# A change to a kernel

A Trainium2 kernel in raw Bass. Each change is traced through the code before it is run; then its result is given, and at the end why.

## The inputs

From the reference program:

~~~python
kernel_name = 'mk_xattn_ffn_d2_seqx_r4_8c0225'
~~~

The reference program's inputs, by name, type and shape:

~~~text
x: float32 [8, 256, 512]
ctx_512: float32 [8, 256, 128]
L0_xattn_Wq: float32 [512, 512]
L0_xattn_Wkv_expand: float32 [1024, 128]
L0_xattn_Wout: float32 [512, 512]
L0_ffn_W1: float32 [2048, 512]
L0_ffn_W2: float32 [512, 2048]
L1_xattn_Wq: float32 [2048, 512]
L1_xattn_w_kc_q: float32 [16, 128, 384]
L1_xattn_w_kc_kv: float32 [16, 128, 128]
L1_xattn_W_qr: float32 [16, 384, 64]
L1_xattn_W_kr: float32 [16, 128, 64]
L1_xattn_Wo: float32 [512, 2048]
L1_ffn_router_w: float32 [8, 512]
L1_ffn_down_w: float32 [8, 16, 512]
L1_ffn_up_w: float32 [8, 512, 16]
~~~

## The kernel

This version passes the check below. Parts that the changes do not touch are left out, as marked.

~~~python
from contextlib import ExitStack
import concourse.bass as bass
from concourse import mybir
F32 = mybir.dt.float32
F32R = mybir.dt.float32r
BF16 = mybir.dt.bfloat16
U32 = mybir.dt.uint32
ALU = mybir.AluOpType
ACT = mybir.ActivationFunctionType
AX = mybir.AxisListType
P = 128
B, S, D = 8, 256, 512
TPB = S // P
TILES = B * TPB
DC = D // P
CTX = 128
DMA = 16
# ... lines 18 to 20 left out
F = 2048
FC = F // P
MAGIC = 1.5 * 2.0 ** 23
# ... lines 24 to 28 left out
    last = None
# ... lines 30 to 32 left out
        last = pe.matmul(out, lh, rh, start=False, stop=stop and n == len(pairs) - 1)
# ... lines 34 to 36 left out
class Memory:
# ... lines 38 to 44 left out
    def sb(self, name, shape, dt=F32):
        return self.stack.enter_context(self.nc.sbuf_tensor(f"{self.phase}_{name}", shape, dt))
    def ps(self, name, shape, dt=F32):
        return self.stack.enter_context(self.nc.psum_tensor(f"{self.phase}_{name}", shape, dt))
    def sem(self, name):
        return self.stack.enter_context(self.nc.semaphore(f"{self.phase}_{name}"))
# ... lines 51 to 59 left out
def tile_stats(dve, x_tile, stats, mean_var):
    dve.bn_stats(stats, x_tile)
    dve.drain()
    return dve.bn_aggr(mean_var, stats)
def inverse_deviations(nc, phase, mv, rstd, loads=(), scale=1.0):
    with Memory(nc, phase) as m:
# ... lines 66 to 68 left out
        var_ready, dev_ready = m.sem("var_ready"), m.sem("dev_ready")
        with m.block() as block:
            @block.sync
            def _(sp):
                for dst, src, arrived in loads:
                    sp.dma_start(dst, src).then_inc(arrived, DMA)
            @block.vector
            def _(dve):
                dve.tensor_scalar(var[:, :], mv[:, :, 1], EPS, None, ALU.add).then_inc(var_ready, 1)
                dve.wait_ge(dev_ready, 1)
                dve.reciprocal(rstd[:, :], dev[:, :])
                dve.drain()
                dve.tensor_tensor(sq[:, :], rstd[:, :], rstd[:, :], ALU.mult)
                dve.drain()
                dve.tensor_tensor(sq[:, :], sq[:, :], var[:, :], ALU.mult)
                dve.drain()
                dve.tensor_scalar(sq[:, :], sq[:, :], -0.5 * scale, 1.5 * scale, ALU.mult, ALU.add)
                dve.drain()
# ... lines 87 to 113 left out
def layer0_attention(nc, io, X, mv, rstd, ident, identb, store, w1_raw, w1_in):
    SCALE = float(HD0) ** -0.5
    with Memory(nc, "a") as m:
# ... lines 117 to 120 left out
        with Memory(nc, "aw") as w:
# ... lines 122 to 126 left out
            x_in, w_in, c_in = [w.sem(f"x_in{g}") for g in range(TILES // 4)], [w.sem(f"w_in{i}") for i in range(3)], w.sem("c_in")
            split_hi = w.sem("split_hi")
            XG = 4
            with w.block() as block:
                @block.sync
                def _(sp):
                    sp.dma_start(raws[0], io["wq0"].rearrange("(c p) n -> p c n", p=P)).then_inc(w_in[0], DMA)
                    sp.dma_start(raws[1], io["wkv0"]).then_inc(w_in[1], DMA)
                    sp.dma_start(raws[2], io["wo0"].rearrange("(c p) n -> p c n", p=P)).then_inc(w_in[2], DMA)
                    sp.dma_start(identf[:, :], io["ident"]).then_inc(c_in, DMA)
                    sp.dma_start(maskf[:, :], io["mask"]).then_inc(c_in, DMA)
                @block.gpsimd
                def _(pool):
                    pool.wait_ge(c_in, 2 * DMA)
# ... lines 141 to 143 left out
                def _(act):
                    for g in range(TILES // XG):
                        act.dma_start(X[:, XG * g:XG * g + XG, :],
                                      io["x"].rearrange("(t p) d -> p t d", p=P)[:, XG * g:XG * g + XG, :]
                                      ).then_inc(x_in[g], DMA)
                    for i, hi in enumerate((wq_h, wkv_h, wo_h)):
                        act.wait_ge(w_in[i], DMA)
                        act.activation(hi[:], raws[i], ACT.Copy).then_inc(split_hi, 1)
                @block.vector
                def _(dve):
                    los = ((wq_h, wq_l), (wkv_h, wkv_l), (wo_h, wo_l))
                    for g in range(TILES // XG):
                        dve.wait_ge(x_in[g], DMA)
# ... lines 157 to 162 left out
                    dve.drain()
# ... lines 164 to 181 left out
        ctx_in, ctx_hi, ctx_lo = m.sem("ctx_in"), m.sem("ctx_hi"), m.sem("ctx_lo")
        y_ready, y_turned, y_hi, y_lo = (m.sem(n) for n in ("y_ready", "y_turned", "y_hi", "y_lo"))
        projected, proj_hi, proj_lo = m.sem("projected"), m.sem("proj_hi"), m.sem("proj_lo")
        valued, v_moved = m.sem("valued"), m.sem("v_moved")
        scored, maxed, exped, inverted, normed = (m.sem(n) for n in ("scored", "maxed", "exped", "inverted", "normed"))
        p_turned, k0_copied, k1_copied = m.sem("p_turned"), m.sem("k0_copied"), m.sem("k1_copied")
        weighted, c_hi, c_lo = m.sem("weighted"), m.sem("c_hi"), m.sem("c_lo")
        put_out, added = m.sem("put_out"), m.sem("added")
# ... lines 190 to 193 left out
        with m.block() as block:
            @block.sync
            def _(sp):
                for b in range(B):
                    if b > 0:
                        sp.wait_ge(ctx_lo, b)
                    sp.dma_start(ctx_raw[:, :], io["ctxT"][:, b * S:(b + 1) * S]).then_inc(ctx_in, DMA)
            @block.tensor
            def _(pe):
                def take_bank(piece):
                    if piece in held_by:
# ... lines 205 to 214 left out
                        elif kind == "out":
                            pe.wait_ge(added, b * TPB + i + 1)
# ... lines 217 to 221 left out
                def scores(b, i):
# ... lines 223 to 233 left out
                    for h in range(4):
                        pe.matmul(s[:, h, 0:P], identb[:, :], maskb[:, :], start=False, stop=False)
                        last = pe.matmul(s[:, h, 2 * P:3 * P], identb[:, :], maskb[:, :], start=False, stop=True)
                    last.then_inc(scored, 1)
                def turn_y(b, i, out):
                    pe.wait_ge(y_ready, b * TPB + i + 1)
                    for c in range(DC):
                        last = pe.transpose(out[:, c * P:(c + 1) * P], y[:, i, c * P:(c + 1) * P], ident[:, :])
                    last.then_inc(y_turned, 1)
                def project(b, i, out):
# ... lines 244 to 248 left out
                    products(pe, out[:, 0:S], [(wq_h[:, c, cols], wq_l[:, c, cols], h[:, c, :], l[:, c, :])
                                               for c in range(DC)])
                    products(pe, out[:, S:2 * S], [(wkv_h[:, cols], wkv_l[:, cols], ch[:, :], cl[:, :])]).then_inc(projected, 1)
                def values(b, i, out):
                    pe.wait_ge(ctx_lo, b + 1)
                    tok = slice(i * P, (i + 1) * P)
                    products(pe, out[:, :], [(cT_h[b % 2][:, tok], cT_l[b % 2][:, tok], wkv_h[:, D:2 * D], wkv_l[:, D:2 * D])]
# ... lines 256 to 308 left out
            def _(act):
                act.dma_start(w1_raw, io["w1"].rearrange("(c p) n -> p c n", p=P)).then_inc(w1_in, DMA)
                def split_context(b):
                    if not b < B:
                        return
                    act.wait_ge(ctx_in, (b + 1) * DMA)
# ... lines 315 to 317 left out
                    act.activation(cT_h[b % 2][:, :], ctx_raw[:, :], ACT.Copy).then_inc(ctx_hi, 1)
                def split_y(b, i):
# ... lines 320 to 323 left out
                    act.activation(yT_h[b % 2][:, :, i * P:(i + 1) * P], out[:, :].rearrange("p (c t) -> p c t", c=DC),
                                   ACT.Copy).then_inc(y_hi, 1)
                def split_proj(b, i):
# ... lines 327 to 330 left out
                    act.activation(qk_h[:, :, i, :], out[:, :].rearrange("p (a t) -> p a t", a=2), ACT.Copy).then_inc(proj_hi, 1)
# ... lines 332 to 343 left out
                def copy_probs(b, i):
                    if not 0 <= b:
                        return
                    for pair, kind in enumerate(("TY", "TZ")):
                        act.wait_ge(p_turned, 3 * (b * 4 + i) + pair + 1)
                        act.activation(pT[:, 2 * pair:2 * pair + 2, 0:S],
                                       work[bank_of[kind, b, i]][:, :].rearrange("p (h t) -> p h t", h=2), ACT.Copy
                                       ).then_inc(k0_copied, 1)
                def split_c(b, i):
# ... lines 353 to 355 left out
                    act.activation(c_h[:, i, :], work[bank_of["pv", b, i]][:, 0:S], ACT.Copy).then_inc(c_hi, 1)
# ... lines 357 to 407 left out
            def _(pool):
                def normalise_y(b, i):
# ... lines 410 to 414 left out
                    pool.tensor_scalar(y[:, i, :], X[:, tile, :], mv[:, tile, 0:1], rstd[:, tile:tile + 1],
                                       ALU.subtract, ALU.mult).then_inc(y_ready, 1)
                def normalise(b, i):
                    for pair in range(2):
                        pool.wait_ge(inverted, 2 * (b * 4 + i) + pair + 1)
                        for q in range(2):
                            p = probs[i % 2][:, 2 * pair:2 * pair + 2, q * P:(2 * q + 1) * P]
                            last = pool.tensor_tensor(p, p, inv[:, pair, q, :].unsqueeze(2).broadcast_to([P, 2, (q + 1) * P]),
                                                      ALU.mult)
# ... lines 424 to 437 left out
            def _(dve):
# ... lines 439 to 443 left out
                def split_y(b, i):
# ... lines 445 to 448 left out
                    dve.tensor_tensor(yT_l[b % 2][:, :, tok], out[:, :].rearrange("p (c t) -> p c t", c=DC),
# ... lines 450 to 490 left out
                def add_output(b, i):
                    if not 0 <= b:
                        return
                    dve.wait_ge(put_out, b * TPB + i + 1)
                    xt = X[:, b * TPB + i, :]
                    dve.tensor_tensor(xt, xt, work[bank_of["out", b, i]][:, :], ALU.add).then_inc(added, 1)
                def new_stats(b):
                    if not 0 <= b:
                        return
                    dve.drain()
                    for i in range(TPB):
                        dve.bn_stats(stats[:, i, :], X[:, b * TPB + i, :])
                    dve.drain()
                    for i in range(TPB):
                        dve.bn_aggr(mv[:, b * TPB + i, :], stats[:, i, :])
# ... lines 506 to 513 left out
                for b in range(B):
# ... lines 515 to 539 left out
                    add_output(b - 1, 0)
# ... lines 541 to 547 left out
                    add_output(b - 1, 1)
                    new_stats(b - 1)
# ... lines 550 to 554 left out
                    maxima(b, 3, 1)
                    split_y(b + 2, 1)
                    move_values(b + 1, 1)
                    split_c(b, 1)
                    invert(b, 3, 0)
                invert(B - 1, 3, 1)
                copy_probs(B - 1, 2)
                split_c(B - 1, 2)
                copy_probs(B - 1, 3)
                split_c(B - 1, 3)
                add_output(B - 1, 0)
                add_output(B - 1, 1)
                new_stats(B - 1)
CH = 4
def quantise_weights(nc, w1_raw, w2_raw, w1, w2, mean, w1_in, w2_in):
    with Memory(nc, "bw") as w:
        raw, dst = ([a.rearrange("p c n -> p (c n)").rearrange("p (c n) -> p c n", c=CH) for a in pair]
                    for pair in ((w1_raw, w2_raw), (w1, w2)))
        part, total = w.sb("part", [P, 2, CH]), w.sb("total", [P, 2])
        ones, scale = w.sb("ones", [P, P]), w.sb("scale", [P, 2])
        all_sums = w.ps("all_sums", [P, 2])
        ones_ready = w.sem("ones_ready")
        act_summed, summed, crossed, rounded = w.sem("act_summed"), w.sem("summed"), w.sem("crossed"), w.sem("rounded")
        with w.block() as block:
            @block.gpsimd
            def _(pool):
                pool.memset(ones[:, :], 1.0).then_inc(ones_ready, 1)
            def arrived(eng, i):
                if i == 0:
                    eng.wait_ge(w1_in, DMA)
                else:
                    eng.wait_ge(w2_in, CH * DMA)
            @block.tensor
            def _(pe):
                pe.wait_ge(ones_ready, 1)
                for i in range(2):
                    pe.wait_ge(summed, i + 1)
                    pe.matmul(all_sums[:, i:i + 1], ones[:, :], total[:, i:i + 1], start=True, stop=True).then_inc(crossed, 1)
            @block.vector
            def _(dve):
                def sums(i):
                    arrived(dve, i)
                    for c in range(CH // 2):
                        dve.tensor_reduce(part[:, i, c:c + 1], raw[i][:, c, :], AX.X, ALU.add, apply_absolute_value=True)
                    dve.drain()
                    dve.wait_ge(act_summed, i + 1)
                    dve.tensor_reduce(total[:, i:i + 1], part[:, i, :], AX.X, ALU.add).then_inc(summed, 1)
                    dve.wait_ge(crossed, i + 1)
                    dve.tensor_scalar(mean[:, i:i + 1], all_sums[:, i:i + 1], 1.0 / (F * D), 1e-5, ALU.mult, ALU.max)
                    dve.drain()
                    dve.reciprocal(scale[:, i:i + 1], mean[:, i:i + 1])
                    dve.drain()
                for i in range(2):
                    sums(i)
                    for c in range(CH):
                        dve.tensor_scalar(raw[i][:, c, :], raw[i][:, c, :], scale[:, i:i + 1], 1.0, ALU.mult, ALU.min)
                        dve.drain()
                        dve.tensor_scalar(raw[i][:, c, :], raw[i][:, c, :], -1.0, MAGIC, ALU.max, ALU.add).then_inc(rounded, 1)
            @block.scalar
            def _(act):
                for i in range(2):
                    arrived(act, i)
                    for c in range(CH // 2, CH):
                        last = act.activation(dst[i][:, c, :], raw[i][:, c, :], ACT.Abs, accum_out=part[:, i, c:c + 1])
                    last.then_inc(act_summed, 1)
                    for c in range(CH):
                        act.wait_ge(rounded, i * CH + c + 1)
                        act.activation(dst[i][:, c, :], raw[i][:, c, :], ACT.Copy, bias=-MAGIC)
def layer0_feed_forward(nc, io, X, mv, rstd, identb, store, w1_raw, w1_in, ahead, ahead_in):
    with Memory(nc, "b") as m:
        w2_raw = store.place("w2_raw", 8, [P, FC, D])
        w1, w2 = store.place("w1", 18, [P, DC, F], BF16), store.place("w2", 22, [P, FC, D], BF16)
        mean = m.sb("mean", [P, 2])
        w2_in = m.sem("w2_in")
        w2_chunks = io["w2"].rearrange("(k c p) n -> k p c n", p=P, k=CH)
        inverse_deviations(nc, "bs", mv, rstd, [(w2_raw[:, c * FC // CH:(c + 1) * FC // CH, :], w2_chunks[c], w2_in)
                                                for c in range(CH)])
# ... lines 632 to 655 stand in the diff
        def after(eng, sem, n):
            if n > 0:
                eng.wait_ge(sem, n)
# ... lines 659 to 712 stand in the diff
                        act.activation(hr[:, :], h[1 - par][:, :], ACT.Copy, scale=q_scale[:, 1:2], bias=MAGIC
                                       ).then_inc(h_rounded, 1)
                    if has(t, 2):
                        for n in range(2):
                            act.wait_ge(upped, 2 * t + n + 5)
# ... lines 718 to 726 stand in the diff
                for t in range(TILES):
                    after(pool, x_quant, t - 1)
                    pool.tensor_scalar(y[t % 2][:, :], X[:, t, :], mv[:, t, 0:1], rstd[:, t:t + 1], ALU.subtract, ALU.mult
                                       ).then_inc(y_ready, 1)
            @block.vector
            def _(dve):
                def scales(i):
                    dve.drain()
                    dve.tensor_scalar(unit[:, i:i + 1], amax[:, i:i + 1], 1e-5, 1.0 / 127.0, ALU.max, ALU.mult)
                    dve.drain()
                    return dve.reciprocal(q_scale[:, i:i + 1], unit[:, i:i + 1])
# ... lines 738 to 752 stand in the diff
                    dve.tensor_scalar(s1[:, par:par + 1], unit[:, 0:1], mean[:, 0:1], None, ALU.mult)
                    dve.drain()
                    dve.tensor_scalar(yr[:, :], y[par][:, :], q_scale[:, 0:1], MAGIC, ALU.mult, ALU.add)
                    dve.drain()
# ... lines 757 to 769 stand in the diff
                        quantise_tokens(t + 3, 1 - par)
                    if has(t, 1):
# ... lines 772 to 783 stand in the diff
        midT = w.sb("midT", [P, PAIRS, P])
        mid = w.sb("mid", [P, H1, R1])
        AT = w.sb("AT", [P, PAIRS, D])
        banks = [w.ps(f"bank{i}", [P, D]) for i in range(4)]
        turned = [w.ps(f"turned{i}", [P, D]) for i in range(4)]
        midT_made, midT_moved, mid_made, mid_moved = w.sem("midT_made"), w.sem("midT_moved"), w.sem("mid_made"), w.sem("mid_moved")
        AT_made, AT_moved, A_made, A_hi, A_lo = (
            w.sem("AT_made"), w.sem("AT_moved"), w.sem("A_made"), w.sem("A_hi"), w.sem("A_lo"))
        PB = D // P
        with w.block() as block:
            @block.sync
            def _(sp):
                for dst, src, arrived in loads[0]:
                    sp.dma_start(dst, src).then_inc(arrived, DMA)
                sp.wait_ge(midT_made, 2)
                for dst, src, arrived in loads[1]:
                    sp.dma_start(dst, src).then_inc(arrived, DMA)
            @block.tensor
            def _(pe):
                pe.wait_ge(ahead_in, 4 * DMA)
                for p in range(PAIRS):
                    out = banks[p // PB][:, p % PB * P:(p % PB + 1) * P]
                    for c in range(3):
                        for i in range(2):
                            last = pe.matmul(out[i * R1:(i + 1) * R1, :], wqr[:, 2 * p + i, c, :], kcq[:, 2 * p + i, c, :],
                                             start=c == 0, stop=c == 2, tile_position=(0, i * R1))
                    if p % PB == PB - 1:
                        last.then_inc(midT_made, 1)
                for g in range(2):
                    pe.wait_ge(midT_moved, g + 1)
                    for p in range(g * PB, (g + 1) * PB):
                        last = pe.transpose(turned[g][:, p % PB * P:(p % PB + 1) * P], midT[:, p, :], ident[:, :])
                    last.then_inc(mid_made, 1)
                for p in range(PAIRS):
                    pe.wait_ge(mid_moved, p // PB + 1)
                    if p >= 2:
                        pe.wait_ge(AT_moved, p - 1)
                    for i in range(2):
                        last = pe.matmul(banks[2 + p % 2][i * R1:(i + 1) * R1, :], mid[:, 2 * p + i, :], wq[:, 2 * p + i, :],
                                         start=True, stop=True, tile_position=(0, i * R1))
                    last.then_inc(AT_made, 1)
                for n in range(2 * DC):
                    g, c = n // DC, n % DC
                    pe.wait_ge(AT_moved, (g + 1) * PB)
                    if n >= 2:
                        pe.wait_ge(A_lo, n - 1)
                    for p in range(g * PB, (g + 1) * PB):
                        last = pe.transpose(turned[2 + n % 2][:, p % PB * P:(p % PB + 1) * P], AT[:, p, c * P:(c + 1) * P],
                                            ident[:, :])
                    last.then_inc(A_made, 1)
            @block.scalar
            def _(act):
                for g in range(2):
                    act.wait_ge(midT_made, g + 1)
                    act.activation(midT[:, g * PB:(g + 1) * PB, :], banks[g][:, :].rearrange("p (h r) -> p h r", h=PB),
                                   ACT.Copy).then_inc(midT_moved, 1)
                for g in range(2):
                    act.wait_ge(mid_made, g + 1)
                    act.activation(mid[:, 2 * g * PB:2 * (g + 1) * PB, :], turned[g][:, :].rearrange("p (h r) -> p h r", r=R1),
                                   ACT.Copy).then_inc(mid_moved, 1)
                for p in range(PAIRS):
                    act.wait_ge(AT_made, p + 1)
                    act.activation(AT[:, p, :], banks[2 + p % 2][:, :], ACT.Copy).then_inc(AT_moved, 1)
                for n in range(2 * DC):
                    act.wait_ge(A_made, n + 1)
                    act.activation(A_h[:, n % DC, n // DC * D:(n // DC + 1) * D], turned[2 + n % 2][:, :], ACT.Copy
                                   ).then_inc(A_hi, 1)
            @block.vector
            def _(dve):
                for n in range(2 * DC):
                    cols = slice(n // DC * D, (n // DC + 1) * D)
                    dve.wait_ge(A_hi, n + 1)
                    dve.tensor_tensor(A_l[:, n % DC, cols], turned[2 + n % 2][:, :], f32(A_h[:, n % DC, cols]),
                                      ALU.subtract).then_inc(A_lo, 1)
def value_weights(nc, io, kr_h, kr_l, VO_h, VO_l, kckv, wo, wo_in, rope_first):
    with Memory(nc, "cv") as w:
        kr = w.sb("kr", [P, H1 * R1])
        banks = [w.ps(f"bank{i}", [P, D]) for i in range(4)]
        kr_in, made, split_hi, split_lo, kr_hi = (
            w.sem("kr_in"), w.sem("made"), w.sem("split_hi"), w.sem("split_lo"), w.sem("kr_hi"))
        with w.block() as block:
            @block.sync
            def _(sp):
                sp.dma_start(kr[:], io["kr"]).then_inc(kr_in, DMA)
# ... lines 868 to 871 left out
            def _(pe):
                pe.wait_ge(wo_in, DMA)
                for h in range(H1):
                    if h >= 4:
                        pe.wait_ge(split_lo, h - 3)
                    pe.matmul(banks[h % 4][:, :], kckv[:, h, :], wo[:, h, :], start=True, stop=True).then_inc(made, 1)
            @block.scalar
            def _(act):
                act.wait_ge(kr_in, DMA)
                act.activation(kr_h[:, :], kr[:, :], ACT.Copy).then_inc(kr_hi, 1)
                for h in range(H1):
                    act.wait_ge(made, h + 1)
                    act.activation(VO_h[:, h, :], banks[h % 4][:, :], ACT.Copy).then_inc(split_hi, 1)
# ... lines 885 to 892 left out
def layer1_attention(nc, io, X, mv, rstd, ident, store, ahead, ahead_in, expert_raw, expert_in):
    with Memory(nc, "c") as m:
        A_h, A_l = (store.place(name, at, [P, DC, H1 * R1], F32R) for name, at in (("A_h", 18), ("A_l", 22)))
        VO_h, VO_l = (store.place(name, at, [P, H1, D], F32R) for name, at in (("VO_h", 0), ("VO_l", 8)))
        wo, wo_in = store.place("wo1", 8, [P, H1, D]), m.sem("wo_in")
# ... lines 898 to 903 left out
        table_in, ctx_in, kv_ready = m.sem("table_in"), m.sem("ctx_in"), m.sem("kv_ready")
        def make_rope(pool, b, par):
            pool.wait_ge(ctx_in, (b + 1) * DMA)
            pool.tensor_tensor(ctx_raw[:], ctx_raw[:], table[:], ALU.mult)
            pool.drain()
            pool.tensor_tensor(ctx_sum[:], ctx_raw[:, 0:2, :], ctx_raw[:, 2:4, :], ALU.add)
            pool.drain()
            pool.tensor_copy(kv_h[par][:], ctx_sum[:])
            pool.drain()
            pool.tensor_tensor(kv_l[par][:], ctx_sum[:], f32(kv_h[par][:]), ALU.subtract).then_inc(kv_ready, 1)
        def rope_first(pool):
            pool.wait_ge(table_in, DMA)
            make_rope(pool, 0, 0)
        first_context = io["ctx1"][0:1, :, :, :].rearrange("b p a s -> p (b a) s")
        score_weights(nc, A_h, A_l, ahead, ahead_in, ident,
                      (((table[:], io["table"], table_in), (ctx_raw[:], first_context, ctx_in)),
                       ((wo, io["wo1"].rearrange("(h k) n -> k h n", k=P), wo_in),)))
        value_weights(nc, io, kr_h, kr_l, VO_h, VO_l, ahead[3], wo, wo_in, rope_first)
        inverse_deviations(nc, "cs", mv, rstd)
        y = m.sb("y", [P, TPB, D])
        yT_h, yT_l = m.sb("yT_h", [P, DC, S], F32R), m.sb("yT_l", [P, DC, S], F32R)
# ... lines 925 to 931 left out
        score = [m.ps(f"score{i}", [P, 2, S]) for i in range(2)]
        turn = [m.ps(f"turn{i}", [P, 2 * S]) for i in range(2)]
        bank_a, bank_b = m.ps("bank_a", [P, D]), m.ps("bank_b", [P, D])
        acc = [m.ps(f"acc{i}", [P, D]) for i in range(TPB)]
        y_ready = m.sem("y_ready")
        a_made, a_hi, a_free = m.sem("a_made"), m.sem("a_hi"), m.sem("a_free")
        b_made, b_hi, b_free = m.sem("b_made"), m.sem("b_hi"), m.sem("b_free")
        scored, maxed, exped, normed = m.sem("scored"), m.sem("maxed"), m.sem("exped"), m.sem("normed")
        turned, turn_hi, turn_lo = m.sem("turned"), m.sem("turn_hi"), m.sem("turn_lo")
        outed, added = m.sem("outed"), m.sem("added")
# ... lines 942 to 946 left out
        def b_no(b, slot, what, last=False):
# ... lines 948 to 960 left out
        with m.block() as block:
            @block.sync
            def _(sp):
                for dst, name in zip(expert_raw, ("wd", "wu", "iota")):
                    src = io[name].rearrange("(c p) n -> p c n", p=P) if name == "wd" else io[name]
                    sp.dma_start(dst[:], src).then_inc(expert_in, DMA)
                with sp.Fori(1, B) as b:
                    sp.wait_ge(kv_ready, b)
                    sp.dma_start(ctx_raw[:], io["ctx1"][bass.ds(b, 1), :, :, :].rearrange("b p a s -> p (b a) s")
                                 ).then_inc(ctx_in, DMA)
            @block.gpsimd
            def _(pool):
                def rope(b, par):
                    if not isinstance(b, int) or b >= 2:
                        pool.wait_ge(b_made, b_no(b - 1, 0, "pv") + 1)
                    make_rope(pool, b, par)
# ... lines 977 to 981 left out
            def _(pe):
                def transpose_y(b, t):
                    bank, made = ((bank_a, a_made), (bank_b, b_made))[t]
                    pe.wait_ge(y_ready, b * TPB + t + 1)
                    for c in range(DC):
                        last = pe.transpose(bank[:, c * P:(c + 1) * P], y[:, t, c * P:(c + 1) * P], ident[:, :])
                    last.then_inc(made, 1)
                def project(par, p, n):
                    pe.wait_ge(a_free, n)
                    cols = slice(p * P, (p + 1) * P)
                    products(pe, bank_a[:, 0:S], [(A_h[:, c, cols], A_l[:, c, cols], yT_h[:, c, :], yT_l[:, c, :])
                                                  for c in range(DC)])
                    products(pe, bank_a[:, S:2 * S], [(kr_h[:, cols], kr_l[:, cols], kv_h[par][:, 1, :], kv_l[par][:, 1, :])]
# ... lines 995 to 1007 left out
                def transpose_probs(s, p):
                    pe.wait_ge(normed, s + 1)
                    for k in range(2):
                        if not first(s):
                            pe.wait_ge(turn_lo, 2 * s - 1 + k)
                        for hq in range(4):
                            last = pe.transpose(turn[k][:, hq * P:(hq + 1) * P], probs[p % 2][:, hq, k * P:(k + 1) * P], ident[:, :])
                        last.then_inc(turned, 1)
                def attend(s, par, n):
                    pe.wait_ge(b_free, n)
                    for k in range(2):
                        pe.wait_ge(turn_lo, 2 * s + k + 1)
                        kv = slice(k * P, (k + 1) * P)
                        pe.matmul(bank_b[:, :], kv_l[par][:, 0, kv], pT_h[:, k, :], start=k == 0, stop=False)
                        pe.matmul(bank_b[:, :], kv_h[par][:, 0, kv], pT_l[:, k, :], start=False, stop=False)
                        last = pe.matmul(bank_b[:, :], kv_h[par][:, 0, kv], pT_h[:, k, :], start=False, stop=k == 1)
                    last.then_inc(b_made, 1)
                def project_out(b, p, n_pv, tiles=range(TPB)):
                    pe.wait_ge(b_free, n_pv + 1)
                    if p == 0 and not first(b):
                        pe.wait_ge(added, b * TPB)
# ... lines 1029 to 1035 left out
                def slots(b, par, is_first, is_last):
                    for p in range(PAIRS):
# ... lines 1038 to 1047 left out
                        if p < LASTP:
                            project(par, p + 1, a_no(b, p, "proj"))
# ... lines 1050 to 1053 left out
                        if p == LASTP and not is_last:
                            pe.wait_ge(b_free, b_no(b, p, "lnt") + 1)
                            pe.wait_ge(kv_ready, b + 2)
                            project(1 - par, 0, a_no(b, p, "proj"))
                            project_out(b, p - 2, b_no(b, p - 1, "pv"), range(1, TPB))
                        if p > 0 or not is_first:
                            attend(s - 1, par if p > 0 else 1 - par, b_no(b, p, "pv", is_last))
# ... lines 1061 to 1072 left out
            def _(act):
                def split_y(t, n):
                    bank, made, hi = ((bank_a, a_made, a_hi), (bank_b, b_made, b_hi))[t]
                    act.wait_ge(made, n + 1)
                    act.activation(yT_h[:, :, t * P:(t + 1) * P], bank[:, :].rearrange("p (c t) -> p c t", c=DC), ACT.Copy
                                   ).then_inc(hi, 1)
                def split_proj(n):
                    act.wait_ge(a_made, n + 1)
                    act.activation(qk_h[:, :], bank_a[:, :], ACT.Copy).then_inc(a_hi, 1)
                def split_context(n):
                    act.wait_ge(b_made, n + 1)
                    act.activation(c_h[:, :], bank_b[:, :], ACT.Copy).then_inc(b_hi, 1)
                def split_probs(s):
                    for k in range(2):
                        act.wait_ge(turned, 2 * s + k + 1)
                        act.activation(pT_h[:, k, :], turn[k][:, :], ACT.Copy).then_inc(turn_hi, 1)
# ... lines 1089 to 1098 left out
                def slots(b, par, is_first, is_last):
# ... lines 1100 to 1121 left out
            def _(dve):
                def normalise_y(b):
                    for t in range(TPB):
                        tile = b * TPB + t
                        dve.tensor_scalar(y[:, t, :], X[:, bass.ds(tile, 1), :].rearrange("p a d -> p (a d)"),
                                          mv[:, bass.ds(tile, 1), 0:1].rearrange("p a d -> p (a d)"),
                                          rstd[:, bass.ds(tile, 1)], ALU.subtract, ALU.mult).then_inc(y_ready, 1)
                def split_y(t, n):
# ... lines 1130 to 1132 left out
                    dve.tensor_tensor(yT_l[:, :, cols], bank[:, :].rearrange("p (c t) -> p c t", c=DC), f32(yT_h[:, :, cols]),
# ... lines 1134 to 1149 left out
                def normalise(s, p):
                    dve.wait_ge(exped, s + 1)
                    dve.reciprocal(inv[:, :], sums[:, :])
                    dve.drain()
                    for i in range(4):
                        last = dve.tensor_scalar(probs[p % 2][:, i, :], probs[p % 2][:, i, :], inv[:, i:i + 1], None, ALU.mult)
                    last.then_inc(normed, 1)
                def add_output(b):
                    for t in range(TPB):
                        xt = X[:, bass.ds(b * TPB + t, 1), :].rearrange("p a d -> p (a d)")
                        dve.wait_ge(outed, b * TPB + t + 1)
                        dve.tensor_tensor(xt, xt, acc[t][:, :], ALU.add).then_inc(added, 1)
                def new_stats(b, t):
                    xt = X[:, bass.ds(b * TPB + t, 1), :].rearrange("p a d -> p (a d)")
                    tile_stats(dve, xt, stats[:, t, :], new_mv[:, t, :])
                    dve.drain()
                    dve.tensor_copy(mv[:, bass.ds(b * TPB + t, 1), :].rearrange("p a d -> p (a d)"), new_mv[:, t, :])
                def slots(b, par, is_first, is_last):
                    for p in range(PAIRS):
# ... lines 1169 to 1184 left out
                        if p == 1 and not is_first:
                            add_output(b - 1)
                        if p in (3, 4) and not is_first:
                            new_stats(b - 1, p - 3)
# ... lines 1189 to 1195 left out
                add_output(B - 1)
                dve.drain()
                for t in range(TPB):
                    new_stats(B - 1, t)
def layer1_experts(nc, out_dram, X, mv, rstd, ident, expert_raw, expert_in):
    GE, WIDTH = G + E, 256
    UP = 3
    with Memory(nc, "d") as m:
        wd, wu, iota = expert_raw
        wd_h, wd_l = m.sb("wd_h", [P, DC, WIDTH], F32R), m.sb("wd_l", [P, DC, WIDTH], F32R)
        wu_h, wu_l = m.sb("wu_h", [P, D], F32R), m.sb("wu_l", [P, D], F32R)
        var, dev, sq = m.sb("var", [P, TILES]), m.sb("dev", [P, TILES]), m.sb("sq", [P, TILES])
        two = lambda name, shape, dt=F32: [m.sb(f"{name}{i}", shape, dt) for i in range(2)]
        y = two("y", [P, TPB, D])
        yT_h, yT_l = two("yT_h", [P, TPB, DC, P], F32R), two("yT_l", [P, TPB, DC, P], F32R)
# ... lines 1211 to 1216 left out
        turn = m.ps("turn", [P, TPB, DC, P])
        hidden = [m.ps(f"hidden{i}", [P, TPB, S]) for i in range(2)]
        turn_g = m.ps("turn_g", [P, 4 * P])
        up = [m.ps(f"up{i}", [P, D]) for i in range(UP)]
        var_ready, dev_ready, rstd_ready = m.sem("var_ready"), m.sem("dev_ready"), m.sem("rstd_ready")
        y0_ready, y_ready, turned, y_hi, y_lo = (m.sem(n) for n in ("y0_ready", "y_ready", "turned", "y_hi", "y_lo"))
        hid, maxed, exped, acted = m.sem("hid"), m.sem("maxed"), m.sem("exped"), m.sem("acted")
        gated, g_ready, g_turned, g_hi, g_lo = (m.sem(n) for n in ("gated", "g_ready", "g_turned", "g_hi", "g_lo"))
        upped, added, stored = m.sem("upped"), m.sem("added"), m.sem("stored")
        wd_hi, wd_lo, wu_hi, wu_lo = m.sem("wd_hi"), m.sem("wd_lo"), m.sem("wu_hi"), m.sem("wu_lo")
# ... lines 1227 to 1233 left out
        with m.block() as block:
            @block.sync
            def _(sp):
                dst = out_dram.rearrange("(t p) d -> p t d", p=P)
                for tile in range(TILES):
                    sp.wait_ge(added, tile + 1)
                    sp.dma_start(dst[:, tile, :], X[:, tile, :]).then_inc(stored, DMA)
                sp.wait_ge(stored, TILES * DMA)
            @block.tensor
            def _(pe):
# ... lines 1244 to 1252 left out
                def expert_out(b):
# ... lines 1254 to 1256 left out
                    for t in range(TPB):
                        tile, tok = b * TPB + t, slice(t * P, (t + 1) * P)
                        if tile >= UP:
                            pe.wait_ge(added, tile - UP + 1)
                        products(pe, up[tile % UP][:, :], [(g_h[b % 2][:, tok], g_l[b % 2][:, tok], wu_h[:, :], wu_l[:, :])]
                                 ).then_inc(upped, 1)
# ... lines 1263 to 1269 left out
                def turn_y(b):
                    if b == 0:
                        pe.wait_ge(y0_ready, 1)
                    else:
                        pe.wait_ge(y_ready, b)
# ... lines 1275 to 1289 left out
            def _(act):
                def weights(b):
# ... lines 1292 to 1297 left out
                    act.drain().then_inc(exped, 1)
# ... lines 1299 to 1302 left out
                def split_gated(b):
                    act.wait_ge(g_turned, b + 1)
                    if b >= 2:
                        act.wait_ge(upped, (b - 1) * TPB)
                    act.activation(g_h[b % 2][:, :], turn_g[:, 0:TPB * P], ACT.Copy).then_inc(g_hi, 1)
                def split_y(b):
# ... lines 1309 to 1311 left out
                    act.activation(yT_h[b % 2][:], turn[:], ACT.Copy).then_inc(y_hi, 1)
                act.wait_ge(var_ready, 1)
                act.activation(dev[:, :], var[:, :], ACT.Sqrt).then_inc(dev_ready, 1)
                act.wait_ge(expert_in, 3 * DMA)
                act.activation(wd_h[:, :, 0:GE], wd[:], ACT.Copy).then_inc(wd_hi, 1)
                act.activation(wd_h[:, :, GE:WIDTH], wd[:, :, 0:WIDTH - GE], ACT.Copy).then_inc(wd_hi, 1)
                for s in steps:
# ... lines 1319 to 1325 left out
                    if s == -2:
                        act.activation(wu_h[:], wu[:], ACT.Copy).then_inc(wu_hi, 1)
            @block.gpsimd
            def _(pool):
                def normalise(b):
                    if b >= 2:
                        pool.wait_ge(turned, b - 1)
                    normalise_y(pool, b).then_inc(y_ready, 1)
                def apply_gates(b):
# ... lines 1335 to 1338 left out
                    pool.tensor_tensor(units, units, gates, ALU.mult).then_inc(g_ready, 1)
# ... lines 1340 to 1355 left out
            def _(dve):
                def deviations():
                    dve.tensor_scalar(var[:, :], mv[:, :, 1], EPS, None, ALU.add).then_inc(var_ready, 1)
                    dve.wait_ge(dev_ready, 1)
                    dve.reciprocal(rstd[:, :], dev[:, :])
                    dve.drain()
                    dve.tensor_tensor(sq[:, :], rstd[:, :], rstd[:, :], ALU.mult)
                    dve.drain()
                    dve.tensor_tensor(sq[:, :], sq[:, :], var[:, :], ALU.mult)
                    dve.drain()
                    dve.tensor_scalar(sq[:, :], sq[:, :], -0.5, 1.5, ALU.mult, ALU.add)
                    dve.drain()
                    dve.tensor_tensor(rstd[:, :], rstd[:, :], sq[:, :], ALU.mult)
                    dve.drain().then_inc(rstd_ready, 1)
                def choose(b):
# ... lines 1371 to 1374 left out
                    dve.drain()
                    for t in range(TPB):
                        dve.max(top[:, t, :], logits[:, t, :])
                    dve.drain()
                    dve.tensor_scalar(neg_max[b % 2][:, :], top[:, :, 0], -1.0, None, ALU.mult).then_inc(maxed, 1)
                    for t in range(TPB):
                        dve.max_index(index[:, t, :], top[:, t, :], logits[:, t, :])
                    dve.drain()
                    dve.tensor_copy(index_f[:], index[:, :, 0:2])
                    dve.drain()
                    dve.tensor_tensor(chosen[:], iota[:, :].unsqueeze(1).unsqueeze(1).broadcast_to([P, TPB, 2, E]),
                                      index_f[:].unsqueeze(3).broadcast_to([P, TPB, 2, E]), ALU.is_equal)
                    dve.drain()
                    dve.tensor_tensor(mask[b % 2][:], chosen[:, :, 0, :], chosen[:, :, 1, :], ALU.add)
                def gates(b):
                    w, total = weight[b % 2], sums[b % 2]
                    dve.drain()
# ... lines 1392 to 1394 left out
                    dve.drain()
                    dve.tensor_tensor(gate[b % 2][:], gate[b % 2][:], total[:, :].unsqueeze(2).broadcast_to([P, TPB, E]),
                                      ALU.mult).then_inc(gated, 1)
                deviations()
                normalise_y(dve, 0).then_inc(y0_ready, 1)
                for s in steps:
# ... lines 1401 to 1408 left out
                    if 0 <= s - 1 < B:
                        for tile in range((s - 1) * TPB, s * TPB):
                            dve.wait_ge(upped, tile + 1)
                            dve.tensor_tensor(X[:, tile, :], X[:, tile, :], up[tile % UP][:, :], ALU.add).then_inc(added, 1)
# ... lines 1413 to 1416 left out
def program(nc, io, out):
    with Memory(nc, "g") as g:
        X = g.sb("x", [P, TILES, D])
# ... lines 1420 to 1422 left out
        identb = g.sb("identb", [P, P], BF16)
        store = Store(nc, g, 28)
        w1_raw = store.place("w1_raw", 0, [P, DC, F])
        ahead = (store.place("wq1", 0, [P, H1, D]), store.place("kcq", 8, [P, H1, 3, P]),
                 store.place("wqr", 14, [P, H1, 3, R1]), store.place("kckv", 26, [P, H1, CTX]))
        w1_in, ahead_in = g.sem("w1_in"), g.sem("ahead_in")
        expert_raw = (g.sb("wd", [P, DC, G + E]), g.sb("wu", [P, D]), g.sb("iota", [P, E]))
        expert_in = g.sem("expert_in")
# ... lines 1431 to 1471 left out
def kernel(**inputs):
# ... lines 1473 to 1477 left out
    io = {n: nc.dram_tensor(f"in_{n}", a.shape, mybir.dt.from_np(a.dtype), kind="ExternalInput").ap()
# ... lines 1479 to 1483 left out
~~~

## The check

Each version is built for the chip and then run in the instruction-level simulator with its race detector on. The run must end, and the outputs must be finite and agree with the reference within bounds. A version can fail by a data race, a semaphore race, a deadlock, NaN or inf, wrong values, a read of memory that it has not written, or a refusal by the build. The simulator fills memory that was never written with NaN and refuses most reads of bytes that still belong to an earlier tile. The race detector takes semaphore waits and drains, with what follows from them, as order. Queue order serves between TensorE's matmuls and transposes, except in the row-tile case below; on another engine it does not order a compute instruction's write after an earlier compute instruction's read, whatever the distance. It also counts as data races, when nothing orders them, two engines on one PSUM bank and 32-partition quadrant, reads included; two matmuls from different row tiles of one tiling mode into one bank and quadrant; and two Pool instructions in which different Q7 cores both read or both write the same 16 partitions, the cores being counted from each operand's start partition. A wait on an engine's compute instruction covers its earlier compute instructions. Most reads of SBUF or PSUM bytes last written under another tensor's name are refused, padding included.

## Change 1, to the kernel above

~~~diff
--- before.py
+++ after.py
@@ -632,24 +632,22 @@
         quantise_weights(nc, w1_raw, w2_raw, w1, w2, mean, w1_in, w2_in)
         y, yr = [m.sb(f"y{i}", [P, D]) for i in range(2)], m.sb("yr", [P, D])
         xq = [m.sb(f"xq{i}", [P, D], BF16) for i in range(2)]
-        xqT = m.sb("xqT", [P, DC, P], BF16)
-        s1, s2 = m.sb("s1", [P, 2]), m.sb("s2", [P, 2])
+        xqT = [m.sb(f"xqT{i}", [P, DC, P], BF16) for i in range(2)]
+        s1, s2 = m.sb("s1", [P, 2]), m.sb("s2", [P, 3])
         h = [m.sb(f"h{i}", [P, F]) for i in range(2)]
-        hr, hq = m.sb("hr", [P, F]), m.sb("hq", [P, F], BF16)
-        hqT = m.sb("hqT", [P, FC, P], BF16)
+        hr, hq = m.sb("hr", [P, F]), [m.sb(f"hq{i}", [P, F], BF16) for i in range(2)]
+        hqT = [m.sb(f"hqT{i}", [P, FC, P], BF16) for i in range(2)]
         amax, unit, q_scale = m.sb("amax", [P, 2]), m.sb("unit", [P, 2]), m.sb("q_scale", [P, 2])
         stats = m.sb("stats", [P, 6])
         up = m.ps("up", [P, F])
-        xT = m.ps("xT", [P, DC, P], BF16)
-        hT = m.ps("hT", [P, FC, P], BF16)
-        down = m.ps("down", [P, D])
-        y_ready, x_quant, x_turned, x_copied = m.sem("y_ready"), m.sem("x_quant"), m.sem("x_turned"), m.sem("x_copied")
+        down = [m.ps(f"down{i}", [P, D]) for i in range(2)]
+        y_ready, x_quant, x_turned = m.sem("y_ready"), m.sem("x_quant"), m.sem("x_turned")
         upped, silued = m.sem("upped"), m.sem("silued")
         h_scaled, h_rounded, h_quant = m.sem("h_scaled"), m.sem("h_rounded"), m.sem("h_quant")
-        h_turned, h_copied, downed, added = m.sem("h_turned"), m.sem("h_copied"), m.sem("downed"), m.sem("added")
-        HALF = FC // 2
+        h_turned, downed, added = m.sem("h_turned"), m.sem("downed"), m.sem("added")
+        X_TURN, H_TURN = DC * DMA, FC * DMA
         def all_steps(eng, step):
-            for t in range(-3, TILES):
+            for t in range(-3, TILES + 2):
                 step(t, t % 2)
         def has(t, ahead):
             return 0 <= t + ahead < TILES
@@ -659,54 +657,45 @@
         with m.block() as block:
             @block.sync
             def _(sp):
-                wq, kcq, wqr, kckv = ahead
-                sp.dma_start(kcq, io["kcq"].rearrange("h (c p) k -> p h c k", p=P)).then_inc(ahead_in, DMA)
-                sp.dma_start(wqr, io["wqr"].rearrange("h (c p) r -> p h c r", p=P)).then_inc(ahead_in, DMA)
-                sp.dma_start(wq, io["wq1"].rearrange("(h k) d -> k h d", k=P)).then_inc(ahead_in, DMA)
-                sp.dma_start(kckv, io["kckv"].rearrange("h k d -> k h d")).then_inc(ahead_in, DMA)
+                def turn_tokens(t):
+                    sp.wait_ge(x_quant, t + 1)
+                    after(sp, upped, 2 * (t - 1))
+                    for c in range(DC):
+                        sp.dma_start(xqT[t % 2][:, c, :], xq[t % 2][:, c * P:(c + 1) * P], transpose=True).then_inc(x_turned, DMA)
+                def turn_hidden(t):
+                    sp.wait_ge(h_quant, t + 1)
+                    after(sp, downed, t - 1)
+                    for c in range(FC):
+                        sp.dma_start(hqT[t % 2][:, c, :], hq[t % 2][:, c * P:(c + 1) * P], transpose=True).then_inc(h_turned, DMA)
+                def step(t, par):
+                    if has(t, 3):
+                        turn_tokens(t + 3)
+                    if has(t, 1):
+                        turn_hidden(t + 1)
+                all_steps(sp, step)
             @block.tensor
             def _(pe):
                 def step(t, par):
-                    if has(t, 0):
-                        pe.wait_ge(h_quant, t + 1)
-                        after(pe, h_copied, 2 * t)
-                        for c in range(FC):
-                            last = pe.transpose(hT[:, c, :], hq[:, c * P:(c + 1) * P], identb[:, :])
-                            if c == HALF - 1:
-                                last.then_inc(h_turned, 1)
-                        last.then_inc(h_turned, 1)
                     if has(t, 2):
-                        pe.wait_ge(x_copied, t + 3)
+                        pe.wait_ge(x_turned, (t + 3) * X_TURN)
                         for n in range(4):
                             if n % 2 == 0:
                                 after(pe, silued, 2 * t + 3 + n // 2)
                             for c in range(DC):
-                                last = pe.matmul(up[:, n * D:(n + 1) * D], xqT[:, c, :], w1[:, c, n * D:(n + 1) * D],
+                                last = pe.matmul(up[:, n * D:(n + 1) * D], xqT[par][:, c, :], w1[:, c, n * D:(n + 1) * D],
                                                  start=c == 0, stop=c == DC - 1)
                             if n % 2:
                                 last.then_inc(upped, 1)
-                    if has(t, 0):
-                        after(pe, added, t)
+                    if has(t, -1):
+                        pe.wait_ge(h_turned, t * H_TURN)
+                        after(pe, added, t - 2)
                         for c in range(FC):
-                            if c % HALF == 0:
-                                pe.wait_ge(h_copied, 2 * t + 1 + c // HALF)
-                            last = pe.matmul(down[:, :], hqT[:, c, :], w2[:, c, :], start=c == 0, stop=c == FC - 1)
+                            last = pe.matmul(down[1 - par][:, :], hqT[1 - par][:, c, :], w2[:, c, :], start=c == 0, stop=c == FC - 1)
                         last.then_inc(downed, 1)
-                    if has(t, 3):
-                        pe.wait_ge(x_quant, t + 4)
-                        after(pe, x_copied, t + 3)
-                        for c in range(DC):
-                            last = pe.transpose(xT[:, c, :], xq[1 - par][:, c * P:(c + 1) * P], identb[:, :])
-                        last.then_inc(x_turned, 1)
                 all_steps(pe, step)
             @block.scalar
             def _(act):
                 def step(t, par):
-                    if has(t, 0):
-                        for i in range(2):
-                            act.wait_ge(h_turned, 2 * t + i + 1)
-                            act.activation(hqT[:, i * HALF:(i + 1) * HALF, :], hT[:, i * HALF:(i + 1) * HALF, :], ACT.Copy
-                                           ).then_inc(h_copied, 1)
                     if has(t, 1):
                         act.wait_ge(h_scaled, t + 2)
                         after(act, h_quant, t + 1)
@@ -718,9 +707,11 @@
                             cols = slice(n * F // 2, (n + 1) * F // 2)
                             act.activation(h[par][:, cols], up[:, cols], ACT.Silu, scale=s1[:, par:par + 1]
                                            ).then_inc(silued, 1)
-                    if has(t, 3):
-                        act.wait_ge(x_turned, t + 4)
-                        act.activation(xqT[:], xT[:], ACT.Copy).then_inc(x_copied, 1)
+                wq, kcq, wqr, kckv = ahead
+                act.dma_start(kcq, io["kcq"].rearrange("h (c p) k -> p h c k", p=P)).then_inc(ahead_in, DMA)
+                act.dma_start(wqr, io["wqr"].rearrange("h (c p) r -> p h c r", p=P)).then_inc(ahead_in, DMA)
+                act.dma_start(wq, io["wq1"].rearrange("(h k) d -> k h d", k=P)).then_inc(ahead_in, DMA)
+                act.dma_start(kckv, io["kckv"].rearrange("h k d -> k h d")).then_inc(ahead_in, DMA)
                 all_steps(act, step)
             @block.gpsimd
             def _(pool):
@@ -738,15 +729,15 @@
                 def add_output(t, par):
                     dve.wait_ge(downed, t + 1)
                     xt = X[:, t, :]
-                    dve.scalar_tensor_tensor(xt, down[:, :], s2[:, par:par + 1], xt, ALU.mult, ALU.add
+                    dve.scalar_tensor_tensor(xt, down[par][:, :], s2[:, t % 3:t % 3 + 1], xt, ALU.mult, ALU.add
                                              ).then_inc(added, 1)
                 def scale_hidden(t, par):
                     dve.wait_ge(silued, 2 * t + 2)
                     dve.tensor_reduce(amax[:, 1:2], h[par][:, :], AX.X, ALU.max, apply_absolute_value=True)
                     scales(1).then_inc(h_scaled, 1)
-                    dve.tensor_scalar(s2[:, par:par + 1], unit[:, 1:2], mean[:, 1:2], None, ALU.mult)
+                    dve.tensor_scalar(s2[:, t % 3:t % 3 + 1], unit[:, 1:2], mean[:, 1:2], None, ALU.mult)
                 def quantise_tokens(t, par):
-                    after(dve, x_turned, t - 1)
+                    after(dve, x_turned, (t - 1) * X_TURN)
                     dve.wait_ge(y_ready, t + 1)
                     dve.tensor_reduce(amax[:, 0:1], y[par][:, :], AX.X, ALU.max, apply_absolute_value=True)
                     scales(0)
@@ -757,13 +748,13 @@
                     dve.tensor_scalar(xq[par][:, :], yr[:, :], -MAGIC, 127.0, ALU.add, ALU.min).then_inc(x_quant, 1)
                 def quantise_hidden(t):
                     dve.wait_ge(h_rounded, t + 1)
-                    after(dve, h_turned, 2 * t)
-                    dve.tensor_scalar(hq[:, :], hr[:, :], -MAGIC, 127.0, ALU.add, ALU.min).then_inc(h_quant, 1)
+                    after(dve, h_turned, (t - 1) * H_TURN)
+                    dve.tensor_scalar(hq[t % 2][:, :], hr[:, :], -MAGIC, 127.0, ALU.add, ALU.min).then_inc(h_quant, 1)
                 def new_stats(t):
                     tile_stats(dve, X[:, t, :], stats[:, :], mv[:, t, :])
                 def step(t, par):
-                    if has(t, -1):
-                        add_output(t - 1, 1 - par)
+                    if has(t, -2):
+                        add_output(t - 2, par)
                     if has(t, 1):
                         scale_hidden(t + 1, 1 - par)
                     if has(t, 3):
@@ -772,12 +763,9 @@
                         quantise_hidden(t + 1)
                     else:
                         dve.drain()
-                    if has(t, -1):
-                        new_stats(t - 1)
+                    if has(t, -2):
+                        new_stats(t - 2)
                 all_steps(dve, step)
-                add_output(TILES - 1, (TILES - 1) % 2)
-                dve.drain()
-                new_stats(TILES - 1)
 def score_weights(nc, A_h, A_l, ahead, ahead_in, ident, loads):
     with Memory(nc, "cw") as w:
         wq, kcq, wqr, _ = ahead
~~~

### Trace

1. The hunks in order.
- Allocation: `xqT`, `hq` and `hqT` become pairs, `s2` grows to three columns, PSUM `xT` and `hT` go, `down` becomes a pair, `x_copied` and `h_copied` go. `X_TURN` = 4*16 = 64 and `H_TURN` = 16*16 = 256. Steps run from -3 to TILES+1 = 17.
- SP: the four `ahead` loads leave. `turn_tokens` issues 4 DMA transposes per tile on `x_turned`; `turn_hidden` issues 16 per tile on `h_turned`.
- PE: both transposes are removed; the up product reads `xqT[par]`, and the down product moves one step later and reads `hqT[1 - par]` into `down[1 - par]`.
- ACT: the PSUM copies are removed and the `ahead` loads are placed here.
- DVE: `s2` is indexed t % 3, turn waits are scaled, and output addition and statistics run at t-2 inside the steps; the tail is removed.

2. Are the transposes legal? Each takes a [128,128] bf16 SBUF block to a [128,128] bf16 SBUF block, from SP. The Trainium skill's DMA page asks for HWDGE, an SBUF destination, 2-byte data, a partition count that is a multiple of 16 and 32-byte alignment. Block starts are multiples of 256 bytes. The ACT queue carries only plain loads, so there is one transposing stream. `xqT[f, c, token]` = `xq[token, c*128+f]`, which is the layout that the matmul needs as lhsT. Legal, with the right meaning.

3. PSUM and SBUF. `up` is 8 KiB, four banks, and `down` two banks, so six of eight. SBUF growth is 1 + 4 + 4 KiB. `w1_raw` at slot 0 and `w2_raw` at 8, each 32 KiB, put a store slot at 4 KiB if they abut, so 28 slots are 112 KiB; X is 32 KiB. The feed-forward buffers are y 4, yr 2, xq 2, xqT 2, h 16, hr 8, hq 8, hqT 8 = 50 KiB. That makes 194 KiB plus a few KiB of experts' weights and small tiles, with some room under 208 KiB. The store class is left out, so this is an estimate.

4. Slot parity. At step t, PE's up product handles tile t+2, parity `par`, and reads `xqT[par]`; correct. Its down product handles t-1, parity 1-par. At t=1: tile 0 in `hqT[0]`, `down[0]`. At t=16: tile 15, slot 1. `after(pe, added, t - 2)` means that tile t-3, the former holder of that `down` slot, was added. At t=3 it waits for added >= 1, tile 0. That closes the bank reuse.

5. `s2`. At step t, `add_output(t - 2)` reads column (t-2)%3 and `scale_hidden(t + 1)` writes column (t+1)%3, the same one. Is the write ordered after the read? The `scales(1)` call between begins with `dve.drain()`. Closed. X written by `add_output` then read by `new_stats(t-2)`: while has(t,1) holds, drains in `scale_hidden` intervene; at t=15, 16 and 17 the `else: dve.drain()` does. At t=17 tile 15 is added and its statistics made.

6. Reuse of the destinations. `turn_tokens(k)` waits for upped >= 2(k-1), so tiles through k-2 have been multiplied: `xqT[k%2]` is free. `turn_hidden(k)` waits for downed >= k-1, tiles through k-2. These are matmul counts, each from ordered TensorE instructions. Fine.

7. Deadlock? SP step t needs upped for tile t+1, made in PE step t-1, whose down product needs hidden t-2, issued in SP step t-3. `turn_hidden(t+1)` needs downed t, PE step t, which needs tokens t+2 (SP step t-1) and added t-2 (DVE step t-1). DVE step t needs downed t-1, from PE step t-1. Dependencies point backwards or to earlier places in a step. No cycle.

8. What do the transpose waits cover? PE waits `pe.wait_ge(x_turned, (t + 3) * X_TURN)`: for tile 0 at t=-2, the value 64. SP issues tile 0's four DMAs after x_quant 1. Tile 1 then asks for x_quant >= 2 and `after(sp, upped, 0)`, which emits nothing. DVE's `quantise_tokens(1)` has `after(dve, x_turned, 0)`, also nothing. So tile 1's transposes can be in flight with tile 0's, on the same semaphore, and none of these lines waits for the first 64.

9. Could queue order rescue it? The DMA page of the Trainium skill states that completion is not FIFO per issuing engine, that each participating SDMA engine posts its own +1, and that two DMAs in flight sharing a semaphore can satisfy a wait before the first has landed. Tile 1 may supply, say, 10 increments while tile 0 still owes 10, so the value 64 is met with `xqT[0]` incomplete. The wait can be met by different increments.

10. Does the steady state close it? Tokens k+1 need upped >= 2k, tiles through k-1, and quantise(k+1) needs x_turned >= k*64, tiles through k-1. Neither covers tile k. PE's wait for k, (k+1)*64, remains open to k+1's increments. DVE's own wait (k*64 before rewriting `xq`) is equally mixed with tile k's DMAs.

11. Hidden side, middle trip k=5. SP issues tile 6 after h_quant 7 and downed >= 5, tiles through 4. DVE quantises tile 6 after h_turned >= 5*256 = 1280, nominally tiles 0 to 4. PE waits for 1536 for tile 5 only in step 6, whereas tile 6 is quantised in DVE step 5, needing only the up product of PE step 4. So tiles 5 and 6 are both outstanding and either's increments can meet 1536. Same defect, sixteen DMAs deep.

12. Compare the printed uses elsewhere: `w2_in` waits for CH*DMA, `ahead_in` for 4*DMA and `expert_in` for 3*DMA, each the full total of all DMAs on the semaphore; `x_in` is one semaphore per group. None is a partial count with later DMAs possibly in flight.

13. `ahead` loads on ACT: they are issued in the same block, after `quantise_weights` has closed its own block, and `ahead_in` still totals 64. Nothing new arises.

14. Weighing: arithmetic, slots, space and legality appear sound. The fault is partial-count waits on `x_turned` and `h_turned` with a later tile's DMAs in flight, met first at tile 0's token wait. A data race on `xqT` would be its consequence, but the ambiguous wait is the root. The forecast is a semaphore race; the residual doubt is whether the detector counts DMAs of one queue as completing in order.

Verdict before the run: it fails with a semaphore race (chance of passing: 14 in 100).

### Result

The version failed with a semaphore race.

~~~text
SemaphoreRace: PE (I-5281) waits for semaphore $149 b_x_turned >= 64, which can be met by SP (I-4899) (incremented it to 16), SP (I-4900) (incremented it to 32), SP (I-4901) (incremented it to 48), SP (I-4902) (incremented it to 64) and also by SP (I-4904) (incremented it to 80), SP (I-4905) (incremented it to 96), SP (I-4906) (incremented it to 112), SP (I-4907) (incremented it to 128): on hardware the wait may pass after either.
~~~

## Trying a fix

Steps 8 to 11 found this. PE's wait for `b_x_turned >= 64` is meant for tile 0 (I-4899 to I-4902), but tile 1 (I-4904 to I-4907) increments the same semaphore. Step 11's `h_turned` shares the slip. Each needs one semaphore per buffer slot.

~~~diff
--- before.py
+++ after.py
@@ -642,8 +642,8 @@
         up = m.ps("up", [P, F])
         down = [m.ps(f"down{i}", [P, D]) for i in range(2)]
-        y_ready, x_quant, x_turned = m.sem("y_ready"), m.sem("x_quant"), m.sem("x_turned")
+        y_ready, x_quant, x_turned = m.sem("y_ready"), m.sem("x_quant"), [m.sem(f"x_turned{i}") for i in range(2)]
         upped, silued = m.sem("upped"), m.sem("silued")
         h_scaled, h_rounded, h_quant = m.sem("h_scaled"), m.sem("h_rounded"), m.sem("h_quant")
-        h_turned, downed, added = m.sem("h_turned"), m.sem("downed"), m.sem("added")
+        h_turned, downed, added = [m.sem(f"h_turned{i}") for i in range(2)], m.sem("downed"), m.sem("added")
         X_TURN, H_TURN = DC * DMA, FC * DMA
         def all_steps(eng, step):
@@ -662,10 +662,10 @@
                     after(sp, upped, 2 * (t - 1))
                     for c in range(DC):
-                        sp.dma_start(xqT[t % 2][:, c, :], xq[t % 2][:, c * P:(c + 1) * P], transpose=True).then_inc(x_turned, DMA)
+                        sp.dma_start(xqT[t % 2][:, c, :], xq[t % 2][:, c * P:(c + 1) * P], transpose=True).then_inc(x_turned[t % 2], DMA)
                 def turn_hidden(t):
                     sp.wait_ge(h_quant, t + 1)
                     after(sp, downed, t - 1)
                     for c in range(FC):
-                        sp.dma_start(hqT[t % 2][:, c, :], hq[t % 2][:, c * P:(c + 1) * P], transpose=True).then_inc(h_turned, DMA)
+                        sp.dma_start(hqT[t % 2][:, c, :], hq[t % 2][:, c * P:(c + 1) * P], transpose=True).then_inc(h_turned[t % 2], DMA)
                 def step(t, par):
                     if has(t, 3):
@@ -678,5 +678,5 @@
                 def step(t, par):
                     if has(t, 2):
-                        pe.wait_ge(x_turned, (t + 3) * X_TURN)
+                        pe.wait_ge(x_turned[par], (t // 2 + 2) * X_TURN)
                         for n in range(4):
                             if n % 2 == 0:
@@ -688,5 +688,5 @@
                                 last.then_inc(upped, 1)
                     if has(t, -1):
-                        pe.wait_ge(h_turned, t * H_TURN)
+                        pe.wait_ge(h_turned[1 - par], (t + 1) // 2 * H_TURN)
                         after(pe, added, t - 2)
                         for c in range(FC):
@@ -738,5 +738,5 @@
                     dve.tensor_scalar(s2[:, t % 3:t % 3 + 1], unit[:, 1:2], mean[:, 1:2], None, ALU.mult)
                 def quantise_tokens(t, par):
-                    after(dve, x_turned, (t - 1) * X_TURN)
+                    after(dve, x_turned[par], t // 2 * X_TURN)
                     dve.wait_ge(y_ready, t + 1)
                     dve.tensor_reduce(amax[:, 0:1], y[par][:, :], AX.X, ALU.max, apply_absolute_value=True)
@@ -749,5 +749,5 @@
                 def quantise_hidden(t):
                     dve.wait_ge(h_rounded, t + 1)
-                    after(dve, h_turned, (t - 1) * H_TURN)
+                    after(dve, h_turned[t % 2], t // 2 * H_TURN)
                     dve.tensor_scalar(hq[t % 2][:, :], hr[:, :], -MAGIC, 127.0, ALU.add, ALU.min).then_inc(h_quant, 1)
                 def new_stats(t):
~~~

Tile k+2 shares tile k's semaphore, but its DMAs follow `upped` or `downed` for tile k, hence PE's wait, and `x_quant` or `h_quant` for k+2, hence DVE's wait. Tile 0 waits for 64 and 256, tile 2 for 128 and 512. The new risk is a wrong parity or count. Both were checked at the first steps. A fault in left-out lines, or one that the first stop hid, remains the smaller doubt. Chance of passing: 85 in 100.

The patched version passed the check.

The run confirms that the check finds no further fault in the patched version; it was not run on a chip. The patch cures the fault: each tile's DMAs are issued after the waits on the semaphore's earlier tile. It gives up no overlap, since neighbouring tiles of one kind may still be in flight together, and adds one semaphore for tokens and one for hidden values. The `h_turned` hunks were not tested alone.

## Why change 1 failed

The deciding rule is in the Trainium skill's DMA page: completion is not FIFO per issuing engine, and two in-flight DMAs sharing a semaphore can satisfy a wait before the first has landed. A chip could therefore multiply an incomplete `xqT[0]`: harm, though not run. Before the change, PE made the transposes, and TensorE instructions complete in program order, so a running count was sound.

The trace in hindsight. Steps 8 and 9 decided it, and the runs bear them out.

Step 11 is false in "needing only the up product of PE step 4". DVE step 5 also waits for downed >= 4, x_turned >= 448, `y_ready`, `h_rounded` and, as the step itself says, h_turned >= 1280. Its conclusion stands, since none of these covers all of tile 5's hidden transposes. The first run stopped at `x_turned`, so the `h_turned` fault was never reported; the patched version removes it.

Step 3 rested on left-out store code. The result settles the doubt whether the checker orders one queue's DMA increments on one semaphore: for these two tiles' DMAs it does not.

To carry over. When PE transposes are replaced by DMAs that increment a running semaphore, check for each partial-count wait that every later tile's DMA on that semaphore is issued either after the wait has passed or after the DMAs that the wait counts have completed; issue order on one queue supplies neither.
